# A change to a kernel

A Trainium2 kernel in raw Bass. Each change is traced through the code before it is run; then its result is given, and at the end why.

## The inputs

From the reference program:

~~~python
kernel_name = 'mk_decoder_preln_d4_seqx_r8_3a02b1'
~~~

The reference program's inputs, by name, type and shape:

~~~text
x: float32 [16, 64, 128]
ctx_1024: float32 [16, 64, 128]
mask_Bx1x1xS2_ff0: float32 [16, 1, 1, 64]
L0_attn_w_qkv: float32 [384, 128]
L0_attn_w_proj: float32 [128, 128]
L0_attn_b_proj: float32 [128]
L0_attn_q_gamma: float32 [8]
L0_attn_q_beta: float32 [8]
L0_attn_k_gamma: float32 [8]
L0_attn_k_beta: float32 [8]
L0_xattn_wq: float32 [128, 128]
L0_xattn_wk: float32 [128, 128]
L0_xattn_wv: float32 [128, 128]
L0_xattn_fc_w: float32 [128, 128]
L0_xattn_fc_b: float32 [128]
L0_xattn_rel_table: float32 [511, 16]
L0_ffn_router_weight: float32 [64, 128]
L0_ffn_expert_bias: float32 [64]
L0_ffn_w1: float32 [64, 128, 64]
L0_ffn_w2: float32 [64, 64, 128]
L0_ffn_sw1: float32 [256, 128]
L0_ffn_sw2: float32 [128, 256]
L1_attn_w_qkv: float32 [128, 384]
L1_attn_scale: float32 [16, 1, 1]
L1_attn_w_out: float32 [128, 128]
L1_attn_b_out: float32 [128]
L1_xattn_tgt_bias: float32 [1, 1, 64, 64]
L1_xattn_src_wq: float32 [128, 128]
L1_xattn_src_bq: float32 [128]
L1_xattn_src_wk: float32 [128, 128]
L1_xattn_src_bk: float32 [128]
L1_xattn_src_wv: float32 [128, 128]
L1_xattn_src_bv: float32 [128]
L1_xattn_src_wo: float32 [128, 128]
L1_xattn_src_bo: float32 [128]
L1_xattn_tgt_wq: float32 [128, 128]
L1_xattn_tgt_bq: float32 [128]
L1_xattn_tgt_wk: float32 [128, 128]
L1_xattn_tgt_bk: float32 [128]
L1_xattn_tgt_wv: float32 [128, 128]
L1_xattn_tgt_bv: float32 [128]
L1_xattn_tgt_wo: float32 [128, 128]
L1_xattn_tgt_bo: float32 [128]
L1_xattn_lstm_w: float32 [384, 512]
L1_xattn_lstm_b: float32 [512]
L1_xattn_ffn_w1: float32 [128, 512]
L1_xattn_ffn_b1: float32 [512]
L1_xattn_ffn_w2: float32 [512, 128]
L1_xattn_ffn_b2: float32 [128]
L1_ffn_ln1_g: float32 [128]
L1_ffn_ln1_b: float32 [128]
L1_ffn_Wqkv: float32 [128, 384]
L1_ffn_Wproj: float32 [128, 128]
L1_ffn_ln2_g: float32 [128]
L1_ffn_ln2_b: float32 [128]
L1_ffn_Wgate: float32 [128, 8]
L1_ffn_W1: float32 [8, 128, 512]
L1_ffn_b1: float32 [8, 512]
L1_ffn_W2: float32 [8, 512, 128]
L1_ffn_b2: float32 [8, 128]
L2_attn_W: float32 [128, 128]
L2_attn_b: float32 [128]
L2_xattn_w_q: float32 [128, 128]
L2_xattn_w_k: float32 [128, 128]
L2_xattn_w_v: float32 [128, 128]
L2_xattn_w_o: float32 [128, 128]
L2_ffn_gate_w: float32 [128, 16]
L2_ffn_gate_b: float32 [16]
L2_ffn_ew1: float32 [16, 128, 256]
L2_ffn_ew3: float32 [16, 128, 256]
L2_ffn_ew2: float32 [16, 256, 128]
L2_ffn_sw1: float32 [2, 128, 256]
L2_ffn_sw3: float32 [2, 128, 256]
L2_ffn_sw2: float32 [2, 256, 128]
L3_attn_Wq: float32 [128, 1024]
L3_attn_Wk: float32 [128, 1024]
L3_attn_Wv: float32 [128, 1024]
L3_attn_Wb: float32 [128, 8]
L3_attn_Wa: float32 [128, 8]
L3_attn_A_log: float32 [8]
L3_attn_dt_bias: float32 [8]
L3_attn_Wg: float32 [128, 1024]
L3_attn_o_norm_w: float32 [128]
L3_attn_Wo: float32 [1024, 128]
L3_attn_W_fc: float32 [128, 512]
L3_attn_W_proj: float32 [512, 128]
L3_xattn_Wq: float32 [128, 128]
L3_xattn_bq: float32 [128]
L3_xattn_Wk: float32 [128, 128]
L3_xattn_bk: float32 [128]
L3_xattn_Wv: float32 [128, 128]
L3_xattn_bv: float32 [128]
L3_xattn_Wo: float32 [128, 128]
L3_xattn_bo: float32 [128]
L3_ffn_w_gate: float32 [384, 128]
L3_ffn_w_up: float32 [384, 128]
L3_ffn_w_down: float32 [128, 384]
~~~

## The kernel

This version passes the check below. Parts that the changes do not touch are left out, as marked.

~~~python
from contextlib import ExitStack, contextmanager
import numpy as np
import concourse.bass as bass
from concourse import mybir
ALU = mybir.AluOpType
ACT = mybir.ActivationFunctionType
AX = mybir.AxisListType
F32 = mybir.dt.float32
UINT = mybir.dt.uint32
INT = mybir.dt.int32
BF16 = mybir.dt.bfloat16
P = 128
# ... lines 13 to 15 left out
TILES = TOK // P
# ... lines 17 to 115 left out
def decoder_kernel(nc, d, out, first=0, last=12):
# ... lines 117 to 130 left out
    with ctx:
        PS = ctx.enter_context(nc.psum_tensor("PS", [P, 8, HALF], F32))
# ... lines 133 to 144 left out
        identb = sb("identb", [P, P], BF16)
# ... lines 146 to 148 left out
        onesb = sb("onesb", [P, P], BF16)
# ... lines 150 to 186 left out
        with phase("loaded", "made", "zeroed") as (block, s):
# ... lines 188 to 204 left out
            def _(dve):
                dve.wait_ge(s["loaded"], 64)
                for dst, name in ((identb, "ident"), (causalb, "causal"), (strictb, "strict"),
                                  (upperb, "upper"), (onesb, "ones")):
# ... lines 209 to 228 left out
            sp.wait_ge(rest_loaded, 128)
        def norm_factors(dve, c, rooted, src, eps, rms, counted, root=1):
            if not counted:
                for t in range(TILES):
                    c.mark(dve.bn_stats(stats[:, t, :], src[:, t, :]))
                c.join()
            for t in range(TILES):
                c.mark(dve.bn_aggr(mv[:, t, :], stats[:, t, :]))
            c.join()
            if rms:
                c.step(dve.tensor_tensor(rstd[:, :], mv[:, :, 0], mv[:, :, 0], ALU.mult))
                c.step(dve.tensor_tensor(mv[:, :, 1], mv[:, :, 1], rstd[:, :], ALU.add))
                c.step(dve.memset(mv[:, :, 0], 0.0))
# ... lines 242 to 247 stand in the diff
                    @block.gpsimd
                    def _(pool):
                        beside(pool, s["beside"])
                @block.vector
                def _(dve):
                    norm_factors(dve, Chain(dve, s["stat"]), s["rooted"], src, eps, rms, counted)
                    for t in range(TILES):
                        dve.tensor_scalar(dst[:, t, :], src[:, t, :], mv[:, t, 0:1], rstd[:, t:t + 1],
# ... lines 256 to 265 stand in the diff
                    act.wait_ge(s["stat"], (1 if counted else 2) * TILES + (4 if rms else 1))
                    act.activation(rstd[:, :], rstd[:, :], ACT.Sqrt).then_inc(s["rooted"], 1)
                    for h in range(2):
                        act.wait_ge(s["turned"], 4 * h + 4)
                        o = dstT[:, h * HALF:(h + 1) * HALF]
                        if gain is None:
                            act.activation(o, PS[:, h, :], ACT.Copy).then_inc(s["copied"], 1)
                        else:
                            act.activation(o, PS[:, h, :], ACT.Identity, bias=shift, scale=gain)\
                               .then_inc(s["copied"], 1)
                    act.wait_ge(s["copied"], 2)
        def normalize_twice(src, mid, dst, dstT, eps, eps2, gain=None, shift=None, rms=False, load=None):
            with phase("stat", "rooted", "stat2", "normed", "turned", "copied") as (block, s):
                if load is not None:
                    block.sync(load)
                @block.vector
                def _(dve):
                    norm_factors(dve, Chain(dve, s["stat"]), s["rooted"], src, eps, False, False)
                    c = Chain(dve, s["stat2"])
                    for t in range(TILES):
                        c.mark(dve.tensor_scalar(mid[:, t, :], src[:, t, :], mv[:, t, 0:1], rstd[:, t:t + 1],
                                                 ALU.subtract, ALU.mult))
                        if t > 0:
                            dve.wait_ge(s["stat2"], 2 * t - 1)
                            c.mark(dve.bn_stats(stats[:, t - 1, :], mid[:, t - 1, :]))
                    c.join()
                    c.mark(dve.bn_stats(stats[:, TILES - 1, :], mid[:, TILES - 1, :]))
                    c.join()
                    norm_factors(dve, c, s["rooted"], mid, eps2, rms, True, 2)
                    for t in range(TILES):
                        dve.tensor_scalar(dst[:, t, :], mid[:, t, :], mv[:, t, 0:1], rstd[:, t:t + 1],
# ... lines 297 to 306 stand in the diff
                    act.wait_ge(s["stat"], 2 * TILES + 1)
                    act.activation(rstd[:, :], rstd[:, :], ACT.Sqrt).then_inc(s["rooted"], 1)
                    act.wait_ge(s["stat2"], 3 * TILES + (4 if rms else 1))
                    act.activation(rstd[:, :], rstd[:, :], ACT.Sqrt).then_inc(s["rooted"], 1)
                    for h in range(2):
                        act.wait_ge(s["turned"], 4 * h + 4)
                        o = dstT[:, h * HALF:(h + 1) * HALF]
                        if gain is None:
                            act.activation(o, PS[:, h, :], ACT.Copy).then_inc(s["copied"], 1)
                        else:
                            act.activation(o, PS[:, h, :], ACT.Identity, bias=shift, scale=gain)\
                               .then_inc(s["copied"], 1)
                    act.wait_ge(s["copied"], 2)
        TWICE = BIG[3][:, 1024:3072]
        def copy_twice(act, src):
            return act.activation(TWICE.rearrange("p (b c k) -> p b c k", b=BATCH, c=2),
                                  src[:, :].rearrange("p (b k) -> p b k", b=BATCH).unsqueeze(2)
# ... lines 324 to 329 left out
            for k in parts:
                src = PS[rows, 4 + 2 * k:6 + 2 * k, :].rearrange("p k (b j r e) -> p (k b) j r e", b=4, j=8, r=2)
                copy(8 * k + 8, VD[rows, 8 * k:8 * k + 8, :, half, 0:HD], src[:, :, :, half, :])
        def normalize_and_project(q_item, k_item, values, counted):
            with phase("stat", "rooted", "normed", "turned", "copied", "twice", "made", "evac", "vmade", "vevac") as (block, s):
                @block.tensor
                def _(pe):
                    def products(item, h):
                        pe.matmul(PS[:, 2 + h, :], item[1], item[2][:, h * HALF:(h + 1) * HALF], start=True, stop=True)\
                          .then_inc(s["made"], 1)
                    def some_values(first, last):
                        for b in range(first, last):
                            value_product(pe, b, values[1]).then_inc(s["vmade"], 1)
                    for h in range(2):
# ... lines 344 to 349 stand in the diff
                    some_values(4, 8)
                    pe.wait_ge(s["evac"], 1)
                    for h in range(2):
# ... lines 353 to 358 stand in the diff
                        act.wait_ge(s["vmade"], made)
                        act.activation(dst, src, ACT.Copy).then_inc(s["vevac"], 1)
                    act.activation(idle[:, :], idle[:, :], ACT.Sqrt)
                    copy_twice(act, values[0]).then_inc(s["twice"], 1)
                    act.wait_ge(s["stat"], (1 if counted else 2) * TILES + 1)
                    act.activation(rstd[:, :], rstd[:, :], ACT.Sqrt).then_inc(s["rooted"], 1)
                    for h in range(2):
                        act.wait_ge(s["turned"], 4 * h + 4)
                        act.activation(HT[:, h * HALF:(h + 1) * HALF], PS[:, h, :], ACT.Copy).then_inc(s["copied"], 1)
                    move_values(1, copy)
                @block.vector
                def _(dve):
                    def copy(made, dst, src):
                        dve.wait_ge(s["vmade"], made)
                        dve.tensor_copy(dst, src).then_inc(s["vevac"], 1)
                    def evacuate(item, made):
                        dst, _, _, bias, factor = item
                        dve.wait_ge(s["made"], made)
                        dve.tensor_scalar(dst[:, :].rearrange("p (a b) -> p a b", a=2), PS[:, 2:4, :],
                                          0.0 if bias is None else bias, factor, ALU.add, ALU.mult).then_inc(s["evac"], 1)
                    c = Chain(dve, s["stat"])
                    norm_factors(dve, c, s["rooted"], X, 1e-5, False, counted)
# ... lines 381 to 388 left out
                    dve.wait_ge(s["evac"], 2)
        def project(items, values=None):
            with phase("made", "evac", "twice", "vmade", "vevac") as (block, s):
# ... lines 392 to 395 left out
                        def copy(made, dst, src):
                            act.wait_ge(s["vmade"], made)
                            act.activation(dst, src, ACT.Copy).then_inc(s["vevac"], 1)
                        move_values(1, copy)
                @block.tensor
                def _(pe):
                    for n, (dst, wt, src, bias, factor) in enumerate(items):
                        if n >= 2:
                            pe.wait_ge(s["evac"], n - 1)
                        for h in range(2):
                            pe.matmul(PS[:, 2 * (n % 2) + h, :], wt, src[:, h * HALF:(h + 1) * HALF],
                                      start=True, stop=True).then_inc(s["made"], 1)
                    if values:
                        src, wv = values
# ... lines 410 to 415 stand in the diff
                    view = dst[:, :].rearrange("p (a b) -> p a b", a=2)
                    return view, PS[:, 2 * (n % 2):2 * (n % 2) + 2, :], bias, factor
                @block.vector
                def _(dve):
                    for n in range(len(items)):
                        o, i, bias, factor = evacuate(dve, n)
                        dve.tensor_scalar(o, i, 0.0 if bias is None else bias, factor, ALU.add, ALU.mult)\
                           .then_inc(s["evac"], 1)
                    dve.wait_ge(s["evac"], len(items)) if items else None
                    if values:
                        def copy(made, dst, src):
                            dve.wait_ge(s["vmade"], made)
                            dve.tensor_copy(dst, src).then_inc(s["vevac"], 1)
                        move_values(0, copy)
                        dve.wait_ge(s["vevac"], 4)
        def token_qk(wq, wk, wv, rotate_norm, factor):
# ... lines 432 to 436 left out
            sm = BIG[3][:, 0:G]
            va = BIG[3][:, 512:512 + G]
            rs = BIG[3][:, 768:768 + G]
            wide = lambda a: a.unsqueeze(2).broadcast_to([P, G, HD])
            with phase("made", "copied", "vec", "rooted", "ready", "turned", "evac", "twice", "vmade", "vevac") as (block, s):
                @block.tensor
                def _(pe):
                    for t in range(TILES):
                        ht = HT[:, t * P:(t + 1) * P]
                        o = PS[:, t // 2, (t % 2) * 256:(t % 2) * 256 + 256]
                        pe.matmul(o[:, 0:P], ht, wq, start=True, stop=True)
                        pe.matmul(o[:, P:2 * P], ht, wk, start=True, stop=True).then_inc(s["made"], 1)
                    pe.wait_ge(s["twice"], 1)
# ... lines 450 to 460 stand in the diff
                    act.wait_ge(s["made"], TILES)
                    act.activation(QK.rearrange("p (a b) -> p a b", a=4), PS[:, 0:4, :], ACT.Copy).then_inc(s["copied"], 1)
                    def copy(made, dst, src):
                        act.wait_ge(s["vmade"], made)
                        act.activation(dst, src, ACT.Copy).then_inc(s["vevac"], 1)
                    for half in range(2):
                        move_values(half, copy)
                    if rotate_norm:
                        act.wait_ge(s["vec"], 6)
                        act.activation(rs, va, ACT.Sqrt).then_inc(s["rooted"], 1)
                    for n in range(2):
                        act.wait_ge(s["turned"], TILES * (n + 1))
                        dst = (QT, KT)[n]
                        act.activation(dst[:, :].rearrange("p (a b) -> p a b", a=2), PS[:, 4 + 2 * n:6 + 2 * n, :],
                                       ACT.Copy, scale=factor if n == 0 else 1.0).then_inc(s["evac"], 1)
                    act.wait_ge(s["evac"], 2)
                @block.vector
                def _(dve):
                    c = Chain(dve, s["vec"])
                    dve.wait_ge(s["copied"], 1)
                    if rotate_norm:
# ... lines 482 to 491 left out
                        for name, op in (("L0a_gamma", ALU.mult), ("L0a_beta", ALU.add)):
                            for n in range(2):
                                r = row(name)[:, n * HD:(n + 1) * HD].unsqueeze(1).unsqueeze(1)\
# ... lines 495 to 497 left out
                    rc = cst("rope_c").unsqueeze(1).broadcast_to([P, G, HD])
                    h4 = HD // 2
                    c.mark(dve.tensor_tensor(grp(A), grp(QK), rc, ALU.mult))
                    for x in range(2):
                        sn = cst("rope_s")[:, x * h4:(x + 1) * h4].unsqueeze(1).broadcast_to([P, G, h4])
# ... lines 503 to 513 left out
        def attend(wo, dst, bias=None, bias_row=None, value_bias=None, fresh=False, load=None):
            LAST = TILES + 2
            with phase("masked", "scored", "vec", "subbed", "exped", "turned", "copied", "mixed", "normed",
# ... lines 517 to 524 left out
                if load is not None:
                    block.sync(load)
                @block.gpsimd
                def _(pool):
                    for t in range(TILES):
                        pool.tensor_tensor(
                            KM[t], KT[:, t * P:(t + 1) * P].unsqueeze(1).broadcast_to([P, GROUPS, P]),
                            cst("gmask").unsqueeze(2).broadcast_to([P, GROUPS, P]), ALU.mult).then_inc(s["masked"], 1)
                        if t == 2 and fresh:
                            pool.tensor_copy(dst[:, :, :], bias_row.unsqueeze(1).broadcast_to([P, TILES, P]))\
                                .then_inc(s["based"], 1)
                        elif t == 2 and bias_row is not None:
                            pool.tensor_tensor(dst[:, :, :], dst[:, :, :],
                                               bias_row.unsqueeze(1).broadcast_to([P, TILES, P]), ALU.add)\
                                .then_inc(s["based"], 1)
                @block.tensor
                def _(pe):
                    def add_bias(t, g):
                        o = PS[:, g, 0:256].rearrange("p (r k) -> p r k", r=4)
                        if bias in ("causal", "strict"):
                            m = (causalb if bias == "causal" else strictb)[:, :]
                            pe.matmul(o, identb[:, :], m.unsqueeze(1).broadcast_to([P, 4, SEQ]), start=True, stop=False)
                        elif bias == "src":
                            rows = slice(32 * g, 32 * g + PER)
                            pe.matmul(o, cst("two")[rows, :], SRC[rows, t, :].unsqueeze(1).broadcast_to([PER, 4, SEQ]),
                                      start=True, stop=False)
                        elif bias is not None:
                            for i in range(4):
                                rows = slice(32 * i, 32 * i + 32)
                                to = slice(32 * ((i + g) % 4), 32 * ((i + g) % 4) + 32)
                                a = REL[rows, g, :, :] if bias == "rel" else \
                                    w("c_tgt_odd" if g % 2 else "c_tgt_even")[rows, :].unsqueeze(1).broadcast_to([32, 4, SEQ])
                                pe.matmul(o[to], ident[rows, rows], a, start=True, stop=False)
                    def scores(t):
                        pe.wait_ge(s["masked"], t + 1)
                        if t > 0:
                            pe.wait_ge(s["subbed"], t)
                        for g in range(4):
                            add_bias(t, g)
                        for b in range(PER):
                            q = slice(b * SEQ, (b + 1) * SEQ)
                            for g in range(4):
                                rows = slice(32 * g, 32 * g + 32)
                                mm = pe.matmul(PS[q, g, 0:256].rearrange("p (r k) -> p r k", r=4),
# ... lines 569 to 574 stand in the diff
                            if t > 0:
                                pe.wait_ge(s["copied"], 2 * t - 1 + half)
                            for j in range(4 * half, 4 * half + 4):
                                mm = pe.transpose(PS[:, 4 + half, (j % 4) * P:(j % 4 + 1) * P],
                                                  EX[t % 3][:, j * P:(j + 1) * P], ident)
                            mm.then_inc(s["turned"], 1)
                    def mix(t):
                        if t > 0:
                            pe.wait_ge(s["normed"], t)
                        for half in range(2):
                            pe.wait_ge(s["copied"], 2 * t + 1 + half)
                            for j in range(4 * half, 4 * half + 4):
                                for b in range(PER):
                                    q = slice(b * SEQ, (b + 1) * SEQ)
                                    mm = pe.matmul(mixed[q, 2 * j:2 * j + 2, :], PT[t % 2][:, j, q],
                                                   VD[:, PER * t + b, j, :, :], start=True, stop=True)
                        mm.then_inc(s["mixed"], 1)
                    def turn_out(t):
                        pe.wait_ge(s["normed"], t + 1)
                        if t > 0:
                            pe.wait_ge(s["added"], t)
                        pe.transpose(PS[:, 7, P:2 * P], ON[t % 2], ident).then_inc(s["oturned"], 1)
# ... lines 597 to 602 stand in the diff
                    c = Chain(dve, s["vec"])
                    def shift(t):
                        S = PS[:, 0:4, 0:256].rearrange("p g (r k) -> p g r k", r=4)
                        dve.wait_ge(s["scored"], t + 1)
                        if t > 2:
                            dve.wait_ge(s["turned"], 2 * (t - 2))
                        m = MX[t % 2].rearrange("p (g r) -> p g r", g=4)
                        c.step(dve.tensor_reduce(m, S, AX.X, ALU.max))
                        dve.tensor_tensor(four(EX[t % 3]), S, m.unsqueeze(3).broadcast_to([P, 4, 4, SEQ]), ALU.subtract)\
                            .then_inc(s["subbed"], 1)
                    def normalize_mix(t):
                        r = RI[t % 2]
                        dve.wait_ge(s["mixed"], t + 1)
                        c.step(dve.reciprocal(r, mixed[:, :, HD]))
# ... lines 617 to 620 left out
                        dve.tensor_tensor(ON[t % 2].rearrange("p (h e) -> p h e", e=HD), mixed[:, :, 0:HD],
                                          r.unsqueeze(2).broadcast_to([P, HEADS, HD]), ALU.mult).then_inc(s["normed"], 1)
                    def add(t):
                        if t == 0 and bias_row is not None:
# ... lines 625 to 627 left out
                        if t > 0:
                            count(t - 1)
                    def count(t):
# ... lines 631 to 633 left out
                    count(TILES - 1)
                    c.join()
                @block.scalar
                def _(act):
                    def copy_probs(t):
                        if t > 1:
                            act.wait_ge(s["mixed"], t - 1)
                        for half in range(2):
                            act.wait_ge(s["turned"], 2 * t + half + 1)
                            act.activation(PT[t % 2][:, 4 * half:4 * half + 4, :],
                                           PS[:, 4 + half, :].rearrange("p (j q) -> p j q", j=4), ACT.Copy)\
                                .then_inc(s["copied"], 1)
                    def exponent(t):
                        act.wait_ge(s["subbed"], t + 1)
                        act.activation(EX[t % 3], EX[t % 3], ACT.Exp).then_inc(s["exped"], 1)
                    def copy_out(t):
# ... lines 650 to 652 left out
                        if value_bias is None:
# ... lines 654 to 658 left out
        def lstm_scales(pool, sem):
            gates = lambda a: a.rearrange("p (q g u) -> p q g u", q=4, g=4)
            for name in ("L1x_wx", "L1x_wc"):
                a = gates(w(name))[:, :, 2, :]
                pool.tensor_scalar(a, a, 2.0, None, ALU.mult).then_inc(sem, 1)
            b = w("L1x_lstm_b")[:, 64:96]
            pool.tensor_scalar(b, b, 2.0, None, ALU.mult).then_inc(sem, 1)
            for a in (gates(w("L1x_wh"))[:, :, 0:2, :], gates(w("L1x_wh"))[:, :, 3, :]):
                pool.tensor_scalar(a, a, 0.5, None, ALU.mult).then_inc(sem, 1)
        def turn(src, dstT, scales=None):
            with phase("turned", "copied", "scaled") as (block, s):
                if scales is not None:
                    @block.gpsimd
                    def _(pool):
# ... lines 673 to 681 stand in the diff
                        act.wait_ge(s["turned"], 4 * h + 4)
                        act.activation(dstT[:, h * HALF:(h + 1) * HALF], PS[:, h, :], ACT.Copy).then_inc(s["copied"], 1)
                    act.wait_ge(s["copied"], 2)
        GATE = sb("GATE", [P, TILES, 64])
        def route(srcT, wg, E, K, kind, capacity, prefetch=None, shared_up=None):
            V = E + 8 - K
            n = TILES * E
            cut = lambda i, m: BIG[0][:, i * 512:i * 512 + TILES * m].rearrange("p (t e) -> p t e", t=TILES)
            LG, SCORE, MASK, PROB, TOP = cut(0, E), cut(1, E), cut(2, E), cut(3, E), cut(4, 8)
            VAL = BIG[1][:, 0:TILES * V].rearrange("p (t e) -> p t e", t=TILES)
            REP = BIG[1][:, 1024:1024 + TILES * V].rearrange("p (t e) -> p t e", t=TILES)
            RED = BIG[1][:, 2048:2048 + TILES]
            ORDER = BIG[0][:, 256:256 + n].rearrange("p (t e) -> p t e", t=TILES) if kind != "sigmoid" else None
            MASKB = BIG[1][:, 2304:2304 + n // 2].bitcast(BF16).rearrange("p (t e) -> p t e", t=TILES)
            wide = lambda a: a.unsqueeze(2).broadcast_to([P, TILES, E])
# ... lines 697 to 702 left out
            with phase("logits", "scored", "vec", "masked", "counted", "tried", "summed", "up", "curved") as (block, s):
                if prefetch is not None:
                    @block.sync
                    def _(sp):
                        prefetch(sp)
                @block.tensor
                def _(pe):
                    for t in range(TILES):
                        pe.matmul(logits[:, t, :], srcT[:, t * P:(t + 1) * P], wg, start=True, stop=True)\
                          .then_inc(s["logits"], 1)
                    if shared_up is not None:
                        shared_up[0](pe, s["up"])
                    if kind != "logit":
                        pe.wait_ge(s["masked"], 1)
                        for t in range(TILES):
                            for b in range(t + 1):
                                mm = pe.matmul(before[:, t, :], (upperb if b == t else onesb)[:, :], MASKB[:, b, :],
# ... lines 720 to 725 stand in the diff
                                m = E if i in (0, len(DIGITS)) else 3 * E
                                for t in range(TILES):
                                    mm = pe.matmul(PS[:, 2, 0:m], onesb[:, :], COUNTED[:, 0:m // E, t, :],
                                                   start=t == 0, stop=t == TILES - 1)
                            else:
                                for t in range(TILES):
                                    for b in range(t + 1):
                                        pe.matmul(PS[:, 1, 2 * E * t:2 * E * (t + 1)], (upperb if b == t else onesb)[:, :],
                                                  SPLIT[:, b, :, :], start=b == 0, stop=b == t)
                                for t in range(TILES):
# ... lines 736 to 741 stand in the diff
                        act.wait_ge(s["logits"], TILES)
                        act.activation(SCORE, logits, ACT.Sigmoid).then_inc(s["scored"], 1)
                        shared_up[1](act, s["up"], s["curved"])
                    else:
                        act.wait_ge(s["vec"], 3)
                        act.activation(SCORE, SCORE, ACT.Exp).then_inc(s["scored"], 1)
                @block.vector
                def _(dve):
                    c = Chain(dve, s["vec"])
                    if kind != "sigmoid":
                        dve.wait_ge(s["logits"], TILES)
                        c.mark(dve.tensor_copy(LG, logits))
                        c.step(dve.tensor_reduce(RED, logits, AX.X, ALU.max))
# ... lines 755 to 763 left out
                    else:
                        b = row("L0f_bias" if kind == "sigmoid" else "L2f_b")
                        c.step(dve.tensor_tensor(VAL[:, :, 0:E], SCORE,
                                                 b.unsqueeze(1).broadcast_to([P, TILES, E]), ALU.add))
# ... lines 768 to 775 left out
                    if kind == "logit":
# ... lines 777 to 781 left out
                        over = lambda a: a.unsqueeze(1).broadcast_to([P, TILES, E])
                        bits = lambda n: cst("bits")[:, 3 * n:3 * n + 3].bitcast(UINT).unsqueeze(2).broadcast_to([P, 3, E])
# ... lines 784 to 790 left out
                        c.step(dve.tensor_tensor(threes(CAND).bitcast(UINT),
                                                 DIGIT.bitcast(UINT).unsqueeze(1).broadcast_to([P, 3, E]), bits(0),
                                                 ALU.bitwise_xor))
                        for i, b in enumerate(DIGITS):
                            m = 1 if b < 0 else 3
                            c.step(dve.tensor_tensor(COUNTED[:, 0:m, :, :], PROB.unsqueeze(1).broadcast_to([P, m, TILES, E]),
                                                     threes(CAND)[:, 0:m, :].unsqueeze(2).broadcast_to([P, m, TILES, E]),
# ... lines 798 to 803 left out
                            if b >= 0:
# ... lines 805 to 808 left out
                                c.step(dve.tensor_tensor(threes(CAND).bitcast(UINT), threes(NEXT).bitcast(UINT),
                                                         DIGIT.bitcast(UINT).unsqueeze(1).broadcast_to([P, 3, E]),
# ... lines 811 to 843 left out
                    dve.wait_ge(s["counted"], 1)
# ... lines 845 to 850 left out
        def label(dve, c, E, table, labelled):
# ... lines 852 to 855 left out
            wide = lambda a: a.unsqueeze(2).broadcast_to([P, TILES, E])
            dest = XNR[:, :, P].bitcast(UINT)
            c.mark(dve.tensor_copy(dest, cst("token")))
            c.step(dve.tensor_tensor(V, order, table.unsqueeze(1).broadcast_to([P, TILES, E]), ALU.add))
# ... lines 860 to 878 left out
        def sparse_experts(E, rows, chunks, gated, weights, loaded, table, xs, ys, XS, YS, XT, HID, G, gain, shift, bias, b2,
                           early, dense=None):
# ... lines 881 to 886 left out
            with phase("labelled", "vec", "renamed", "second", "turned", "moved", "made", "acted", "ready", "ymade", "kept",
# ... lines 888 to 894 left out
                def _(pool):
# ... lines 896 to 900 left out
                    for t in range(TILES):
                        pool.wait_ge(s["renamed"], 2 * t + 2)
                        pool.indirect_dma_start(xs, place(INDEX[:, TILES + t:TILES + t + 1]), XNR[:, t, :], None)\
                            .then_inc(s["second"], 16)
# ... lines 905 to 917 left out
                def _(sp):
# ... lines 919 to 921 left out
                    sp.wait_ge(s["second"], 16 * TILES)
# ... lines 923 to 928 left out
                def _(pe):
                    if dense is not None:
                        dense[0](pe, s)
# ... lines 932 to 951 left out
                    def make_down(e):
                        W = weights(e)[-1]
                        if gated:
                            pe.wait_ge(s["ready"], e + 1)
                        else:
                            pe.wait_ge(s["acted"], per * (e + 1))
                        if e > 1:
                            pe.wait_ge(s["kept"], 2 * (e - 1))
                        elif dense is not None:
                            pe.wait_ge(s["dadded"], 2)
                        for b in range(2):
                            o = PS[0:rows, 6 + e % 2, b * P:(b + 1) * P]
                            for c in range(chunks):
# ... lines 965 to 970 stand in the diff
                        if e + 1 < E:
                            turn_slots(e + 1)
                        if e > 0:
                            make_down(e - 1)
                    make_down(E - 1)
                @block.scalar
                def _(act):
                    if dense is not None:
                        dense[1](act, s)
                    def move(e):
                        act.wait_ge(s["turned"], e + 1)
                        if e > 1:
                            act.wait_ge(s["made"], 2 * (e - 1))
                        if gain is None:
# ... lines 985 to 1007 left out
                def _(dve):
                    c = Chain(dve, s["vec"])
# ... lines 1010 to 1015 left out
                    if dense is not None:
                        dense[2](dve, s, rename)
# ... lines 1018 to 1022 left out
                    def keep(e):
# ... lines 1024 to 1028 left out
                        if b2 is not None:
                            c.step(dve.tensor_tensor(y, o, b2[0:rows, e * P:(e + 1) * P].unsqueeze(1).broadcast_to([rows, 2, P]),
# ... lines 1031 to 1035 left out
                    if b2 is not None:
# ... lines 1037 to 1054 left out
        def l1_ffn(counted):
# ... lines 1056 to 1058 left out
            normalize(XR, XN, HT, 1e-5, w("c_ln2_g"), w("c_ln2_b"), counted=True)
# ... lines 1060 to 1075 left out
        def l2_ffn(counted):
            normalize(X, XN, HT, 1e-5, counted=counted)
# ... lines 1078 to 1136 left out
                           (shared_products, shared_curves, shared_sums))
        def l2_attn(counted):
            normalize(X, XN, HT, 1e-5)
            project([(QT, w("L2a_w"), HT, w("c_L2a_b"), 1.0)])
            WW = BIG[0][:, 0:TOK]
            SM = BIG[0][:, TOK:TOK + TILES]
            ww = WW.rearrange("p (t k) -> p t k", t=TILES)
            two = lambda a: a.rearrange("p (a b) -> p a b", a=2)
            quad = lambda a: a.unsqueeze(1).broadcast_to([P, 4, P])
            with phase("scored", "vec", "exped", "weighed", "mixed") as (block, s):
                @block.tensor
                def _(pe):
                    for t in range(TILES):
                        cols = slice(t * P, (t + 1) * P)
# ... lines 1151 to 1162 stand in the diff
                    act.activation(WW, WW, ACT.Tanh).then_inc(s["exped"], 1)
                    act.wait_ge(s["exped"], 1)
                    act.activation(WW, WW, ACT.Exp).then_inc(s["exped"], 1)
                @block.vector
                def _(dve):
                    c = Chain(dve, s["vec"])
                    dve.wait_ge(s["scored"], 1)
                    for h in range(2):
                        c.mark(dve.tensor_tensor(ww[:, 4 * h:4 * h + 4, :], PS[:, h, :].rearrange("p (t k) -> p t k", t=4),
                                                 quad(cst("lw")), ALU.mult))
                    dve.wait_ge(s["exped"], 2)
                    dve.tensor_tensor(ww, ww, cst("off").unsqueeze(1).broadcast_to([P, TILES, P]), ALU.mult)\
                        .then_inc(s["weighed"], 1)
                    dve.wait_ge(s["mixed"], 1)
# ... lines 1177 to 1182 left out
        def l0_ffn(counted):
            normalize(X, XN, HT, 1e-5, counted=counted)
# ... lines 1185 to 1216 left out
            with phase("turned_gates", "copied_gates", "stored", "made", "acted", "ready", "ymade",
                       "copied", "turned", "added") as (block, s):
# ... lines 1219 to 1233 left out
                def _(pe):
# ... lines 1235 to 1261 left out
                    pe.wait_ge(s["copied"], 1)
# ... lines 1263 to 1277 left out
                def _(dve):
# ... lines 1279 to 1283 left out
                    dve.tensor_copy(halves(YT), PS[:, 6:8, :]).then_inc(s["copied"], 1)
# ... lines 1285 to 1288 left out
        def l1_xattn(counted):
            normalize_and_project((QT, w("L1xs_q"), HT, w("c_L1xs_bq"), HD ** -0.5),
                                  (KT, w("L1xs_k"), CT, w("c_L1xs_bk"), 1.0), (CT, w("L1xs_v")), counted)
# ... lines 1292 to 1307 left out
            spread32 = lambda a, n: a[:, n].unsqueeze(2).broadcast_to([P, 18, 32])
# ... lines 1309 to 1331 left out
            with phase("gates", "opened", "gfree", "cell", "tanhed", "made", "hidden", "quantised", "wturned",
                       "wcopied") as (block, s):
                @block.tensor
                def _(pe):
                    def inputs(step):
                        bank = PS[:, step % 2, 0:P]
                        if step > 1:
                            pe.wait_ge(s["opened"], step - 1)
                        pe.matmul(bank, ident, w("L1x_lstm_b"), start=True, stop=False, skip_group_check=True)
                        for src, wt in ((xt, w("L1x_wx")), (ct, w("L1x_wc"))):
                            for q in range(4):
                                pe.matmul(bank[32 * q:32 * q + BATCH], src[:, step, :], wt[:, q * P:(q + 1) * P],
                                          start=False, stop=step == 0 and src is ct, skip_group_check=True)\
# ... lines 1345 to 1400 left out
            with phase("made", "evac", "ymade", "based", "added") as (block, s):
                @block.tensor
                def _(pe):
                    for c in range(4):
                        if c >= 2:
                            pe.wait_ge(s["evac"], 2 * (c - 1))
# ... lines 1407 to 1410 left out
                    pe.wait_ge(s["evac"], 8)
# ... lines 1412 to 1417 left out
                def _(act):
                    for c in range(4):
                        for h in range(2):
                            act.wait_ge(s["made"], 2 * c + h + 1)
                            o = RR[c].rearrange("p (b s) -> p s b", b=BATCH)[:, h * 32:(h + 1) * 32, :]
                            act.activation(o, PS[:, 2 * (c % 2) + h, :].rearrange("p (s b) -> p s b", b=BATCH), ACT.Relu,
                                           scale=0.5, bias=w("c_L1x_b1")[:, c:c + 1]).then_inc(s["evac"], 1)
                @block.gpsimd
                def _(pool):
                    pool.tensor_tensor(X[:, :, :], X[:, :, :],
                                       row("L1x_b2").unsqueeze(1).broadcast_to([P, TILES, P]), ALU.add)\
# ... lines 1429 to 1444 left out
        each = lambda a: a.unsqueeze(1).broadcast_to([P, TILES, P])
        def delta_heads():
# ... lines 1447 to 1490 left out
            def table_decays(dve, s):
                c = Chain(dve, s["table_vec"])
                wide = lambda a: a.unsqueeze(1).broadcast_to([P, TILES, 8])
# ... lines 1494 to 1519 left out
            with phase(*per, "vec", "table_logits", "table_act", "table_vec") as (block, s):
# ... lines 1521 to 1526 left out
                def _(pe):
# ... lines 1528 to 1539 left out
                    def products(bank, left, right, g):
                        for t in range(4 * g, 4 * g + 4):
                            for rows in SIDES:
                                mm = pe.matmul(corner(bank, rows, t), blocks(left)[rows, t, :], blocks(right)[rows, t, :],
                                               start=True, stop=True)
                        return mm
                    def wide_products(bank, left, right, g):
                        for t in range(4 * g, 4 * g + 4):
                            for rows in SIDES:
                                mm = pe.matmul(square(bank, t)[rows, :], blocks(left)[rows, t, :], right[rows, t, :],
                                               start=True, stop=True)
                        return mm
                    def feature_products(bank, left, right, g):
                        for t in range(4 * g, 4 * g + 4):
                            for b, rows in enumerate(SIDES):
                                c = slice(t * P + b * SEQ, t * P + (b + 1) * SEQ)
                                mm = pe.matmul(corner(bank, rows, t), left[:, c], right[:, c], start=True, stop=True)
# ... lines 1557 to 1687 left out
                def _(pool):
                    def spread(h):
                        for dst, mask in ((GS, "tri_str"), (GU, "tri_inc")):
                            pool.tensor_tensor(blocks(dst), cst(mask).unsqueeze(1).broadcast_to([P, TILES, SEQ]),
# ... lines 1692 to 1701 left out
                    def head(h, more):
# ... lines 1703 to 1708 left out
                        all_tiles = lambda m: m.unsqueeze(1).broadcast_to([P, TILES, SEQ])
# ... lines 1710 to 1728 left out
                def _(dve):
# ... lines 1730 to 1750 left out
                    def head(h, more):
                        at = waits(dve, h)
                        c = Chain(dve, s["vec"], h * (FRONT + REST) + FRONT)
                        for g in range(2):
# ... lines 1755 to 1759 left out
                            quad = lambda m: m.unsqueeze(1).broadcast_to([P, 4, SEQ])
# ... lines 1761 to 1820 left out
                    c = Chain(dve, s["vec"])
# ... lines 1822 to 1827 left out
        def l3_attn(counted):
# ... lines 1829 to 1835 left out
            with phase("made", "rect", "evac", "ymade", "added") as (block, s):
                @block.tensor
                def _(pe):
# ... lines 1839 to 1845 left out
                    pe.wait_ge(s["evac"], 4)
# ... lines 1847 to 1852 left out
                def _(act):
                    for c in range(4):
# ... lines 1855 to 1857 left out
                        act.activation(RR[c], RR[c], ACT.Square).then_inc(s["evac"], 1)
# ... lines 1859 to 1868 left out
        def l3_ffn(counted):
# ... lines 1870 to 1878 left out
            normalize(X, XN, HT, 1e-5, counted=counted, beside=warm)
# ... lines 1880 to 1889 left out
            with phase("biased", "found", "pooled", "vec", "scale", "qin", "made", "copied", "rounded", "qgate", "signed", "qup",
# ... lines 1891 to 1906 left out
                def _(pe):
                    for n in range(6):
                        if n >= 4:
                            pe.wait_ge(s["copied"], n - 3)
# ... lines 1911 to 1925 left out
                def _(act):
                    for n in range(3):
                        act.wait_ge(s["made"], n + 1)
                        act.activation(both(part(GT, n)), slot(n), ACT.Copy).then_inc(s["copied"], 1)
# ... lines 1930 to 1949 left out
                def _(dve):
                    c = Chain(dve, s["vec"])
# ... lines 1952 to 1972 left out
                    for n in range(3):
                        dve.wait_ge(s["copied"], n + 1)
# ... lines 1975 to 2014 left out
        def l0_attn(counted):
# ... lines 2016 to 2019 left out
        def l0_xattn(counted):
            normalize_and_project((QT, w("L0x_q"), HT, None, HD ** -0.5), (KT, w("L0x_k"), CT, None, 1.0),
                                  (CT, w("L0x_v")), counted)
            attend(w("L0x_o"), X, "rel", row("L0x_o"))
        def l1_attn(counted):
# ... lines 2025 to 2028 left out
        def l2_xattn(counted):
            normalize_and_project((QT, w("L2x_q"), HT, None, HD ** -0.5), (KT, w("L2x_k"), CT, None, 1.0),
                                  (CT, w("L2x_v")), counted)
            attend(w("L2x_o"), X)
        def l3_xattn(counted):
            normalize_and_project((QT, w("L3x_q"), HT, w("c_L3x_bq"), HD ** -0.5),
                                  (KT, w("L3x_k"), CT, w("c_L3x_bk"), 1.0), (CT, w("L3x_v")), counted)
# ... lines 2036 to 2041 left out
        for f in blocks[first:last]:
            f(f in after_attention and f is not blocks[first])
# ... lines 2044 to 2131 left out
~~~

## The check

Each version is built for the chip and then run in the instruction-level simulator with its race detector on. The run must end, and the outputs must be finite and agree with the reference within bounds. A version can fail by a data race, a semaphore race, a deadlock, NaN or inf, wrong values, a read of memory that it has not written, or a refusal by the build. The simulator fills memory that was never written with NaN and refuses most reads of bytes that still belong to an earlier tile.

## Change 1, to the kernel above

~~~diff
--- before.py
+++ after.py
@@ -242,6 +242,10 @@
             c.step(dve.tensor_scalar(rstd[:, :], mv[:, :, 1], eps, None, ALU.add))
             dve.wait_ge(rooted, root)
             c.step(dve.reciprocal(rstd[:, :], rstd[:, :]))
+        def busy(pe, bank, n):
+            for _ in range(n):
+                pe.matmul(PS[:, bank, :].rearrange("p (r k) -> p r k", r=4), onesb[:, :],
+                          identb[:, :].unsqueeze(1).broadcast_to([P, 4, P]), start=True, stop=True)
         def normalize(src, dst, dstT, eps, gain=None, shift=None, rms=False, counted=False, beside=None):
             with phase("stat", "rooted", "normed", "turned", "copied", "beside") as (block, s):
                 if beside is not None:
@@ -256,10 +260,17 @@
                                           ALU.subtract, ALU.mult).then_inc(s["normed"], 1)
                 @block.tensor
                 def _(pe):
+                    busy(pe, 7, 6)
+                    if not counted:
+                        pe.wait_ge(s["stat"], TILES)
+                        busy(pe, 7, 5)
+                    pe.wait_ge(s["stat"], (1 if counted else 2) * TILES)
+                    busy(pe, 7, 3)
                     for t in range(TILES):
                         pe.wait_ge(s["normed"], t + 1)
                         pe.transpose(PS[:, t // 4, (t % 4) * P:(t % 4 + 1) * P], dst[:, t, :], ident)\
                           .then_inc(s["turned"], 1)
+                    busy(pe, 7, 4)
                 @block.scalar
                 def _(act):
                     act.activation(idle[:, :], idle[:, :], ACT.Sqrt)
@@ -297,10 +308,18 @@
                                           ALU.subtract, ALU.mult).then_inc(s["normed"], 1)
                 @block.tensor
                 def _(pe):
+                    busy(pe, 7, 6)
+                    for count, n in ((TILES, 5), (2 * TILES, 3)):
+                        pe.wait_ge(s["stat"], count)
+                        busy(pe, 7, n)
+                    for count, n in ((4, 5), (2 * TILES, 5), (3 * TILES, 3)):
+                        pe.wait_ge(s["stat2"], count)
+                        busy(pe, 7, n)
                     for t in range(TILES):
                         pe.wait_ge(s["normed"], t + 1)
                         pe.transpose(PS[:, t // 4, (t % 4) * P:(t % 4 + 1) * P], dst[:, t, :], ident)\
                           .then_inc(s["turned"], 1)
+                    busy(pe, 7, 4)
                 @block.scalar
                 def _(act):
                     act.activation(idle[:, :], idle[:, :], ACT.Sqrt)
@@ -344,6 +363,7 @@
                         products(k_item, h)
                     pe.wait_ge(s["twice"], 1)
                     some_values(0, 4)
+                    busy(pe, 0, 4)
                     for t in range(TILES):
                         pe.wait_ge(s["normed"], t + 1)
                         pe.transpose(PS[:, t // 4, (t % 4) * P:(t % 4 + 1) * P], XN[:, t, :], ident).then_inc(s["turned"], 1)
@@ -353,6 +373,7 @@
                         pe.wait_ge(s["copied"], h + 1)
                         products(q_item, h)
                     some_values(8, BATCH)
+                    busy(pe, 0, 5)
                 @block.scalar
                 def _(act):
                     def copy(made, dst, src):
@@ -410,6 +431,10 @@
                         pe.wait_ge(s["twice"], 1)
                         for b in range(BATCH):
                             value_product(pe, b, wv).then_inc(s["vmade"], 1)
+                        pe.wait_ge(s["evac"], 1)
+                        busy(pe, 0, 5)
+                    else:
+                        busy(pe, 7, 4)
                 def evacuate(eng, n):
                     dst, wt, src, bias, factor = items[n]
                     eng.wait_ge(s["made"], 2 * n + 2)
@@ -450,11 +475,16 @@
                     for b in range(BATCH):
                         value_product(pe, b, wv).then_inc(s["vmade"], 1)
                     pe.wait_ge(s["vevac"], 4)
+                    pe.wait_ge(s["copied"], 1)
+                    if rotate_norm:
+                        pe.wait_ge(s["vec"], 12)
+                    busy(pe, 0, 14 if rotate_norm else 10)
                     pe.wait_ge(s["ready"], 1)
                     for n in range(2):
                         for t in range(TILES):
                             pe.transpose(PS[:, 4 + 2 * n + t // 4, (t % 4) * P:(t % 4 + 1) * P],
                                          QK[:, (2 * t + n) * P:(2 * t + n + 1) * P], ident).then_inc(s["turned"], 1)
+                    busy(pe, 0, 6)
                 @block.scalar
                 def _(act):
                     copy_twice(act, HT).then_inc(s["twice"], 1)
@@ -569,6 +599,8 @@
                                                QT[rows, t * P + b * SEQ:t * P + (b + 1) * SEQ], KM[t][rows, :, q],
                                                start=bias is None, stop=True)
                         mm.then_inc(s["scored"], 1)
+                        if t == 0:
+                            busy(pe, 7, 8)
                     def turn_probs(t):
                         pe.wait_ge(s["exped"], t + 1)
                         for half in range(2):
@@ -597,6 +629,7 @@
                     def project_out(t):
                         pe.wait_ge(s["ocopied"], t + 1)
                         pe.matmul(PS[:, 7, 0:P], OT[t % 2], wo, start=True, stop=True).then_inc(s["projected"], 1)
+                    busy(pe, 7, 5)
                     stages((scores, 0), (turn_out, 2), (turn_probs, 1), (project_out, 2), (mix, 1))
                 @block.vector
                 def _(dve):
@@ -673,9 +706,11 @@
                         scales(pool, s["scaled"])
                 @block.tensor
                 def _(pe):
+                    busy(pe, 7, 4)
                     for t in range(TILES):
                         pe.transpose(PS[:, t // 4, (t % 4) * P:(t % 4 + 1) * P], src[:, t, :], ident)\
                           .then_inc(s["turned"], 1)
+                    busy(pe, 7, 4)
                 @block.scalar
                 def _(act):
                     for h in range(2):
@@ -720,6 +755,7 @@
                                                start=b == 0, stop=b == t)
                         mm.then_inc(s["counted"], 1)
                     else:
+                        busy(pe, 7, 10)
                         for i in range(2 + len(DIGITS)):
                             pe.wait_ge(s["tried"], i + 1)
                             if i <= len(DIGITS):
@@ -736,6 +772,7 @@
                                     mm = pe.matmul(PS[:, 3, 0:E], onesb[:, :], SPLIT[:, t, 0, :],
                                                    start=t == 0, stop=t == TILES - 1)
                             mm.then_inc(s["summed"], 1)
+                            busy(pe, 7, 3)
                 @block.scalar
                 def _(act):
                     if kind == "sigmoid":
@@ -965,6 +1002,9 @@
                                 mm = pe.matmul(o, hid(e, c)[:, b * rows:(b + 1) * rows], W[:, c * P:(c + 1) * P],
                                                start=c == 0, stop=c == chunks - 1)
                         mm.then_inc(s["ymade"], 1)
+                    if dense is None:
+                        pe.wait_ge(s["second"], 16 * TILES)
+                        busy(pe, 2, 9)
                     turn_slots(0)
                     for e in range(E):
                         make_up(e)
@@ -1151,12 +1191,16 @@
                         mm = pe.matmul(PS[:, t // 4, (t % 4) * P:(t % 4 + 1) * P], HT[:, cols], QT[:, cols],
                                        start=True, stop=True)
                     mm.then_inc(s["scored"], 1)
+                    busy(pe, 7, 8)
+                    pe.wait_ge(s["exped"], 1)
+                    busy(pe, 7, 8)
                     pe.wait_ge(s["weighed"], 1)
                     for t in range(TILES):
                         pe.matmul(PS[:, 2 + t // 4, (t % 4) * P:(t % 4 + 1) * P], ww[:, t, :], XN[:, t, :],
                                   start=True, stop=True)
                         mm = pe.matmul(PS[:, 4, t:t + 1], ww[:, t, :], cst("ones")[:, 0:1], start=True, stop=True)
                     mm.then_inc(s["mixed"], 1)
+                    busy(pe, 7, 8)
                 @block.scalar
                 def _(act):
                     act.wait_ge(s["vec"], 2)
~~~

### Trace

1. Hunks in order:
- New helper `busy(pe, bank, n)`: n bf16 matmuls, `onesb` stationary, `identb` broadcast [P,4,P] moving, into all 512 columns of one PSUM bank.
- `normalize`: bank 7, waits on `stat`, and a tail.
- `normalize_twice`: bank 7, waits on `stat` and `stat2`, and a tail.
- `normalize_and_project`: bank 0, before the transposes and at the end.
- `project`: with values, a wait on `evac` 1 and bank 0; otherwise bank 7.
- `token_qk`: waits on `copied` 1 and `vec` 12, bank 0, and a bank 0 tail.
- `attend`: bank 7 at the start and after `scores(0)`.
- `turn`: bank 7 on both sides.
- `route`, logit kind: bank 7.
- `sparse_experts` without dense: wait on `second`, bank 2.
- `l2_attn`: bank 7 three times, wait on `exped` 1.

2. Operand legality. The output `PS[:, bank, :]` is 512 fp32, exactly one 2 KiB bank. Both inputs are bf16 in SBUF with 128 partitions from dim 0. The step-0 broadcast has the form that `add_bias` uses on a mask. `identb` and `onesb` are made in the opening phase by the loop after `dve.wait_ge(s["loaded"], 64)`, before any layer. No printed line writes them afterwards. Each result is finite and unused.

3. `start=True` clears written-bits. Could it break an open group? Per the Trainium skill's PSUM page the clear covers one bank and the quadrants written. A `busy` call would have to fall between a start and a stop in its own bank. In `attend` the score groups are in banks 0-3 and `busy` goes to 7. In `route` the groups are in 1, 2 and 3, and each call follows `mm.then_inc(s["summed"], 1)`. No group is cut.

4. `normalize` counts (8 tiles: a half of 512 columns is 4 tiles, two halves). Uncounted: 8 `bn_stats` marks, then 8 `bn_aggr` marks, so `stat` passes 8 and 16. Counted: 8 aggr marks, and the wait is `1 * TILES` = 8. ScalarE's own wait, `(1 if counted else 2) * TILES + (4 if rms else 1)`, agrees with these numbers. PE then takes the eight `normed` waits. VectorE needs nothing from PE on the way. Banks 0 and 1 are the ones ScalarE reads; 7 is read by nobody in the phase.

5. `normalize_twice`. `stat` reaches 8 and 16 likewise. `stat2`: at t=0 one mark, t=1 two more (3), t=2 two (5), and so on to 15 at t=7; the last `bn_stats` makes 16, aggr makes 24. PE waits for 4, 16, 24: all reached, and ScalarE waits 25 or more. Can a different increment meet the wait for 4? All increments come from one VectorE queue, strict FIFO, and no data is guarded by it. Harmless.

6. `normalize_and_project`. First `busy(pe, 0, 4)`: products use banks 2 and 3, values use `4 + 2 * k` upwards. ScalarE reads bank 0 only after `turned` 4, which PE issues later; the skill's tensor page says matmuls complete in program order, so that semaphore covers these writes. The tail `busy(pe, 0, 5)` follows `pe.wait_ge(s["copied"], h + 1)` for h = 0 and 1, so both ScalarE reads are finished.

7. `project`. Item 0 uses banks 0-1, item 1 uses 2-3. With values, `evac` 1 means the bank 0 read of item 0 is finished, while VectorE may still read 2-3. Would a third item use bank 0 again? Yes, and then `evac` 1 would be too weak. Would empty items hang? `if items else None` allows for that case, and `evac` would stay 0. The callers with values are left out; the one printed caller, `l2_attn`, has one item, no values, and takes bank 7. Nothing printed makes either case happen.

8. `token_qk`. Banks 0-3 are read by ScalarE's one copy, which raises `copied` to 1; PE waits for it. VectorE takes `QK` from SBUF after `copied`. Is `vec` 12 reachable before `ready`? `rooted` is triggered at 6. Gamma and beta contribute two operations each, and the rope part starts with `c.mark`, goes over two halves, then more. A reciprocal and a scaling in the left-out lines would give 8, and the affine pair 12. The exact count is not visible, but the constant fits. The transposes write banks 4-7, so the tail in bank 0 meets no reader.

9. `attend`. Bank 7 holds `projected` in columns 0-127 and `oturned` in 128-255. `scores` is stage offset 0, `turn_out` and `project_out` are offset 2. The t=0 call after `scored` therefore precedes the first `turn_out(0)`. Later trips add nothing. Readers of bank 7 wait for semaphores of later PE instructions. The definition of `mixed` is left out; `mix` cannot run before `copied` and comes after both calls too.

10. Tail calls carry no increment. Can one still be in flight when the next phase begins? Possibly. The next ScalarE or VectorE access to bank 7 or 0 then matters. In the printed phases those are reads following a PE semaphore of that phase, and PE completes in order. Example: `normalize` tail in bank 7, then `project` or `attend`; `add` and `copy_out` depend on PE products. The constant operands are never overwritten.

11. `turn` has readers only on banks 0 and 1. `route`: PE waits `tried` i+1 and signals `summed` before the three extra matmuls, so the handshake stays intact; bank 7 has no visible reader. Where `logits` lies is left out.

12. `sparse_experts`: `second` gets 16 per tile from the pool, total 16*TILES; `sp.wait_ge(s["second"], 16 * TILES)` waits for the same total. Those DMAs need `renamed` from VectorE, which with dense None has no printed need of PE. Bank 2 has had no PE output yet in this phase. Slot data is loaded after `second` anyway, so no cycle arises.

13. `l2_attn`: `scored` in 0-1, mixing in 2-3 and 4; bank 7 is free. `exped` is raised to 1 by Tanh, and ScalarE waits on it before Exp, so 1 is unambiguous.

14. Weighing: no printed line gives a fault. The riskiest new access is the bank 0 write in `project` with values, closed for two items by `pe.wait_ge(s["evac"], 1)`; next is the wait for `vec` 12, whose count is partly hidden. The forecast is that the version passes.

Verdict before the run: it passes the check (chance of passing: 85 in 100).

### Result

The version passed the check. It also gave the right result on a Trainium2 chip.

## Why change 1 passed

A near version failed with a semaphore race:

~~~text
SemaphoreRace: PE (I-8108) waits for semaphore $158 second_25 >= 96, which can be met by Pool (I-7991) (incremented it to 16), Pool (I-7995) (incremented it to 32), Pool (I-7999) (incremented it to 48), Pool (I-8003) (incremented it to 64), Pool (I-8007) (incremented it to 80), Pool (I-8011) (incremented it to 96) and also by Pool (I-7999) (incremented it to 48), Pool (I-8003) (incremented it to 64), Pool (I-8007) (incremented it to 80), Pool (I-8011) (incremented it to 96), Pool (I-8015) (incremented it to 112), Pool (I-8019) (incremented it to 128): on hardware the wait may pass after either.
~~~

From that version to this one:

~~~diff
--- before.py
+++ after.py
@@ -1004,6 +1004,6 @@
                         mm.then_inc(s["ymade"], 1)
                     if dense is None:
-                        pe.wait_ge(s["second"], 16 * (TILES - 2))
-                        busy(pe, 2, 14)
+                        pe.wait_ge(s["second"], 16 * TILES)
+                        busy(pe, 2, 9)
                     turn_slots(0)
                     for e in range(E):
~~~

The place that could most easily have broken is the new PE wait on `second` in `sparse_experts`. The pool issues eight indirect DMAs, one per tile, each with `.then_inc(s["second"], 16)`, so the total is 128. `pe.wait_ge(s["second"], 16 * TILES)` asks for all of it, and only one set of increments can give that.

The near version asked for `16 * (TILES - 2)` = 96, the `>= 96` of the message. The message names two sets of six DMAs that reach it: I-7991 to I-8011, and I-7999 to I-8019. The Trainium skill's DMA page says that nothing orders DMAs across the 16 engines, and that with DMAs in flight on one semaphore an intermediate value does not tell whose data has landed. The deciding rule comes from the message and that page: a wait below the total of unordered DMAs can be met by different increments. The checker applied it to PE although the only thing printed straight behind the wait is `busy(pe, 2, 14)`.

The partial waits on `stat` and `stat2` differ: their increments come from VectorE instructions, whose queue the skill calls strict FIFO. The `busy` writes go to banks with no open group and no unordered reader in the printed lines.

The trace in hindsight. The forecast was right. Step 12 decided it: it recounted 16 per tile against a wait for `16*TILES` and matched it to the wait of `sp`. It used the total to exclude a cycle and did not say that a smaller count would race; step 5 put the question of different increments, but only for VectorE. One sentence of step 3 is false: it says that each `busy` call in `route` follows `mm.then_inc(s["summed"], 1)`, but `busy(pe, 7, 10)` stands before the loop. The groups printed in that branch start only after it, in banks 1 to 3, so the conclusion of step 3 holds. Step 8's count to 12 rested on left-out lines and a guess, as did the bank of `logits` in step 11 and the callers of `project` in step 7. The pass settles, for this kernel, that `vec` 12 is reached and that the tail calls of step 10 meet no reported conflict.

To carry over. When a change adds a wait on a semaphore that several DMAs in flight increment, check that every increment it does not count is ordered after the wait or after the increments it counts; otherwise the count can be met by different subsets, even if the wait only paces filler work.
